# A change to a kernel

A Trainium2 kernel in raw Bass. Each change is traced through the code before it is run; then its result is given, and at the end why.

## The inputs

From the reference program:

~~~python
kernel_name = 'mk_vit_tower_cls_d2_tok_img1024_r4_52c7d8'
~~~

The reference program's inputs, by name, type and shape:

~~~text
x: float32 [16, 3, 96, 96]
cls_tok: float32 [1, 1, 256]
L0_tok_W_lin: float32 [256, 768]
L0_tok_b_lin: float32 [256]
L0_tok_class_token: float32 [1, 1, 256]
L0_tok_position_embeddings: float32 [1, 37, 256]
L0_attn_Wq: float32 [256, 1024]
L0_attn_Wk: float32 [256, 1024]
L0_attn_Wv: float32 [256, 1024]
L0_attn_Wg: float32 [256, 1024]
L0_attn_Wa: float32 [256, 16]
L0_attn_ba: float32 [16]
L0_attn_Wo: float32 [1024, 256]
L0_attn_gn_w: float32 [1024]
L0_attn_gn_b: float32 [1024]
L0_ffn_w_q: float32 [256, 512]
L0_ffn_w_k: float32 [256, 512]
L0_ffn_w_gate: float32 [256, 64]
L0_ffn_value_experts: float32 [8, 8, 256, 64]
L0_ffn_output_experts: float32 [8, 8, 64, 256]
L1_attn_key: float32 [512, 2, 256]
L1_attn_value: float32 [512, 2, 256]
L1_attn_mag_q: float32 []
L1_attn_dir_q: float32 [256, 256]
L1_attn_A_q: float32 [8, 256]
L1_attn_B_q: float32 [256, 8]
L1_attn_bias_q: float32 [256]
L1_attn_mag_v: float32 []
L1_attn_dir_v: float32 [256, 256]
L1_attn_A_v: float32 [8, 256]
L1_attn_B_v: float32 [256, 8]
L1_attn_bias_v: float32 [256]
L1_attn_k_w: float32 [256, 256]
L1_attn_k_b: float32 [256]
L1_attn_out_w: float32 [256, 256]
L1_attn_out_b: float32 [256]
L1_ffn_choice_w: float32 [8, 256]
L1_ffn_w1: float32 [8, 256, 512]
L1_ffn_w2: float32 [8, 512, 256]
~~~

## The kernel

This version passes the check below. Parts that the changes do not touch are left out, as marked.

~~~python
from contextlib import ExitStack
import numpy as np
import concourse.bass as bass
from concourse import mybir
F32 = mybir.dt.float32
F32R = mybir.dt.float32r
BF16 = mybir.dt.bfloat16
I32 = mybir.dt.int32
ALU = mybir.AluOpType
ACT = mybir.ActivationFunctionType
AXX = mybir.AxisListType.X
B, S, D = 16, 38, 256
T = B * S
HB, HT = B // 2, T // 2
# ... lines 15 to 17 left out
GMAX = 114
# ... lines 19 to 24 left out
E3, F3, CAP = 8, 512, S * 2 // 8
RC = 64
# ... lines 27 to 41 left out
CST = dict(ident=(0, 128), gn_block=(128, 128), ones=(256, 128), neg_upto=(384, 128), head_sel=(512, H0),
           pos_of=(530, S), image_of=(568, 6 * 8), iota=(664, CAP), desc=(673, E0))
NCST = 681
CSB = dict(ident=(0, 128), unseen_at=(128, 128), unseen=(256, 2 * GMAX + 76), causal=(560, 4 * GMAX),
           causal2=(1016, 4 * 76), same_pos=(1320, 512), other_image=(1832, 128), select=(1960, 4096))
PAD = 64 - S
NCSB = 6056
def psum_order():
    out = []
    add = lambda reader, *name: out.append((name, reader))
    halves = (0, 1)
    def norm(n):
        for hf in halves:
            add("dve", "mean", n, hf)
            add("dve", "meansq", n, hf)
    for hf in halves:
# ... lines 58 to 87 left out
    for hf in halves:
# ... lines 89 to 97 left out
        for hf in halves:
            add("act", "sel", j, hf)
    def value(j):
        for hf in halves:
# ... lines 102 to 105 left out
    for hf in halves:
# ... lines 107 to 155 left out
    for qd in range(4):
        add("dve", "pv2", qd)
    add("dve", "route")
    add("dve", "meansq3")
    add("act", "x_tok", 0)
    add("act", "x_tok", 1)
    add("dve", "probs_t")
    add("act", "x_tok", 2)
    add("dve", "rank_t")
    for g in BY_HALF:
        add("dve", "gather", g)
    for hf in halves:
        add("act", "scatter_t", hf)
    for e in range(E3 + 1):
        if e < E3:
            for f2 in range(2):
                add("act", "hid", e, f2)
        if e >= 1:
# ... lines 174 to 220 left out
def build(nc, io):
    with ExitStack() as ctx:
        def sem(name):
            return ctx.enter_context(nc.semaphore(name))
# ... lines 225 to 253 left out
        small_w = sb("small_w", [128, 128 + KC * WC + 4 * 512 + KC * RC])
        ident = cst[:, 0:128]
# ... lines 256 to 258 left out
        def constb(name):
            o, n = CSB[name]
            return csb[:, o:o + n]
# ... lines 262 to 276 left out
        cut = Cut(small_w)
# ... lines 278 to 281 left out
        choice3 = cut(KC * RC, "p (k n) -> p k n", k=KC)
        cut = Cut(region_x)
# ... lines 284 to 287 left out
        cut = Cut(region_x)
# ... lines 289 to 294 left out
        def by_group(piece):
            return (piece[:, 0:4 * GMAX], piece[:, 4 * GMAX:8 * GMAX], piece[:, 8 * GMAX:8 * GMAX + 4 * 76])
        head_sel = [a[:, 2 * T:2 * T + 8 * 128].rearrange("p (h j) -> p h j", h=8) for a in (act_hi, act_lo)]
        decay = by_group(cut(1216))
        att = by_group(cut(1216))
# ... lines 300 to 308 left out
        cut = Cut(region_x)
        q1, k1 = ([cut(T) for _ in range(2)] for _ in range(2))
        prob1 = [by_group(cut(1216)) for _ in range(2)]
        onehot_rows = region_x[0:64, cut.at:cut.at + T]
        ohwork = region_x[:, cut.at + T:cut.at + T + 384].rearrange("p (g n) -> p g n", g=6)
        prob1t = by_group(cut(1216))
# ... lines 315 to 325 left out
        cut = Cut(region_x)
# ... lines 327 to 334 left out
        cut = Cut(region_x)
        probs = cut(6 * E3, "p (g n) -> p g n", g=6)
        pwork = cut(6 * E3, "p (g n) -> p g n", g=6)
        psum3 = cut(6, "p (g n) -> p g n", g=6)
        pspread = cut(6 * 64, "p (g n) -> p g n", g=6)
        cut(6 * 64)
        pt = cut(2 * GMAX)
        x_space = cut(2 * S * S)
        ptt = cut(256)
        pick_space = region_x[:, cut.at:cut.at + 4 * 512]
        pick = cut(B * E3 * CAP)
        pickw = cut(B * E3 * CAP)
        y_tok = cut(B * D, "p (b n) -> p b n", b=B)
        x_tok = y_tok.rearrange("p b n -> p (b n)")[:, 0:6 * D].rearrange("p (g n) -> p g n", g=6)
        y_t = cut(KC * B * E3 * CAP, "p (k b e c) -> p k b e c", k=KC, b=B, e=E3)
        scatter_t = cut(T + PAD)
# ... lines 351 to 357 stand in the diff
        assert cut.at <= NX
        x_in = x_space[:, 0:KC * E3 * B * CAP].rearrange("p (k e b c) -> p k e b c", k=KC, e=E3, b=B)
        w_mlp = [cut(PIECE) for _ in range(3)] + [raw[:, i, :] for i in range(RAW)]
        assert cut.at <= NX
        onehot_hbm = nc.dram_tensor("onehot_rows", (64, T), F32, kind="Internal").ap()
        second = [(half[:, 0, 0:512], half[:, 0, 512:1024], half[:, 1, 0:512]) for half in (w_hi, w_lo)]
# ... lines 364 to 368 left out
        ring_all, ring = banks("ring", RING)
# ... lines 370 to 386 left out
        tiles_filled = sem("tiles_filled")
        act_evac = sem("act_evac")
        dve_evac = sem("dve_evac")
# ... lines 390 to 446 left out
        exp3_done = sem("exp3_done")
        shifted3 = sem("shifted3")
        spread_done = sem("spread_done")
        rank_done = sem("rank_done")
        pick_done = sem("pick_done")
        pickw_done = sem("pickw_done")
# ... lines 453 to 458 stand in the diff
        res_filled = sem("res_filled")
        res_done = sem("res_done")
        def filled(*name):
            return FILL_NO[name] + 1
        def evacuated(*name):
            return READ_NO[name][1]
        def bank(*name):
            if name in IN_ACC:
                return four[IN_ACC[name]]
            return ring[TILE_NO[name] % RING]
# ... lines 469 to 488 left out
        def _(sp):
# ... lines 490 to 500 left out
            def load_mask(j):
# ... lines 502 to 504 left out
                for par in range(2):
                    row = (2 * c + par) * E0 + e
                    sp.dma_start(chosen[j % MASKS][64 * par:64 * par + 64, :],
                                 onehot_hbm[row:row + 1, :].to_broadcast([64, T])).then_inc(chosen_loaded[j % MASKS], 16)
# ... lines 509 to 533 left out
            for m in range(2 * E3):
# ... lines 535 to 547 left out
        def _(pe):
            mm = nc.tensor.matmul
            next_tile = [0]
            def open_tile(*name):
                assert PSUM_TILES[next_tile[0]][0] == name, (PSUM_TILES[next_tile[0]], name)
                next_tile[0] += 1
                if name in IN_ACC:
                    return four[IN_ACC[name]]
                n = TILE_NO[name]
                if n >= RING:
                    before_it, reader = RING_TILES[n - RING]
                    if reader == "act":
                        pe.wait_ge(act_evac, evacuated(*before_it))
                    else:
                        pe.wait_ge(dve_evac, evacuated(*before_it))
                return ring[n % RING]
            def keep_busy(count, tile=None, numbers=None):
                left, right = numbers or (constb("ident"), constb("select")[:, 0:512])
# ... lines 566 to 568 left out
            def norm(n):
                if n == 0:
                    pe.wait_ge(mean_done, 1)
                for hf in range(2):
# ... lines 573 to 581 left out
                    p = open_tile("mean", n, hf)
# ... lines 583 to 590 left out
                    p = open_tile("meansq", n, hf)
# ... lines 592 to 600 left out
            def project(name, w, rhs, n_out=1):
                p = open_tile(*name)
# ... lines 603 to 659 left out
            def weighted0(l):
                pe.wait_ge(dve_evac, evacuated("v0", l // 4, 5))
                pe.wait_ge(dve_evac, evacuated("score0", l, 3))
                for hf in range(2):
                    p = open_tile("pv0", l, hf)
                    for gi, (t0, r) in enumerate(GRP):
                        for par in range(2):
                            if t0 // HT == hf:
# ... lines 668 to 671 left out
                                last = mm(p[64 * par:64 * par + 64, t0 - hf * HT:t0 - hf * HT + r],
                                          v0[l // 4][0:r, gi, hd:hd + 64], a[0:r, o:o + r],
                                          start=(l < C0 - 1 or gi in (0, 2)), stop=True,
                                          skip_group_check=True)
# ... lines 676 to 750 left out
            for hf in range(2):
                pe.wait_ge(gsq_done, l + hf + 1)
                mm(bank("pv0", l, hf)[:, 0:HT].rearrange("p (b s) -> p b s", s=S), const("gn_block"),
                   gsum[:, HB * hf:HB * hf + HB].unsqueeze(2).to_broadcast([128, HB, S]),
                   start=False, stop=True, skip_group_check=True).then_inc(centred, 1)
# ... lines 756 to 779 left out
            def score1(c, small):
# ... lines 781 to 788 left out
                for x, (t0, r) in enumerate(groups):
                    for par in range(2):
                        last = mm(p[par][0:r, x * r:(x + 1) * r], q1[c % 2][64 * par:64 * par + 64, t0:t0 + r],
                                  k1[c % 2][64 * par:64 * par + 64, t0:t0 + r], start=False, stop=True,
                                  skip_group_check=True)
# ... lines 794 to 869 left out
            for c in range(-1, C1):
                for e in range(E0):
# ... lines 872 to 894 left out
                    if c == 0 and e >= 4:
# ... lines 896 to 898 left out
                        p = open_tile("dora", w, kc)
                        mm(p[:, 0:D], lora[:, (2 * w) * D + kc * 128:(2 * w) * D + (kc + 1) * 128],
                           lora[:, (2 * w + 1) * D:(2 * w + 2) * D], start=True, stop=True).then_inc(tiles_filled, 1)
                    if c == 1 and e == 5:
                        pe.wait_ge(dora_sq, 4)
                        p = open_tile("fro")
                        pe.wait_ge(loaded["choice"], 16)
                        for kc in range(KC):
                            mm(p[:, 16:16 + E3], mean_set[:, :], choice3[:, kc, 0:E3], start=(kc == 0), stop=(kc == KC - 1))
# ... lines 908 to 923 left out
            def project2nd(mc, run):
                t0, n = RUN2[run]
                tiles = [(open_tile("q2", mc, run)[:, 0:n], wq2_hl), (open_tile("k2", mc, run)[:, 0:n], wk2_hl)]
# ... lines 927 to 937 left out
            def scores2(mc, j0):
                pe.wait_ge(act_evac, evacuated("k2", mc, 1))
                pe.wait_ge(dve_evac, evacuated("q2", mc, 1))
                p = [open_tile("score2", mc, j) for j in (j0, j0 + 1)]
                for i in range(2):
                    mm(p[i][:, 0:320], constb("ident"), constb("same_pos")[:, 0:320], start=True, stop=True)
                for quad in range(QUADS):
                    qd, sg = quad % 4, quad // 4
                    for i in range(2):
                        rows2 = slice(32 * (j0 + i), 32 * (j0 + i) + 32)
                        last = mm(p[i][32 * qd:32 * qd + 32, 64 * sg:64 * sg + 64],
                                  q2[rows2, mc, 32 * quad:32 * quad + 32],
                                  kpair[rows2, mc, quad].rearrange("p e t -> p (e t)"),
                                  start=False, stop=True, skip_group_check=True)
# ... lines 952 to 961 left out
            def values2(g):
                pe.wait_ge(dve_evac, evacuated("score2", 0, 1 if g < 2 else 3))
                p = open_tile("v2", g)
# ... lines 965 to 984 left out
            p = [open_tile("pv2", qd) for qd in range(4)]
            for _ in range(FILL2):
                mm(p[0][:, 320:512], constb("ident"), constb("select")[:, 0:192], start=True, stop=True)
# ... lines 988 to 1004 left out
            def residual(k):
                for p in range(2):
                    for kc in range(KC):
                        for t in range(2):
                            b = 4 * k + 2 * p + t
                            at = kc * T + b * S
# ... lines 1011 to 1016 stand in the diff
                for gi in BY_HALF[3 * hf:3 * hf + 3]:
                    t0, n = GRP[gi]
                    for kc in range(KC):
                        last = mm(route[0:n, gi * RC:(gi + 1) * RC], h[:, kc, t0:t0 + n], choice3[:, kc, :],
                                  start=(kc == 0), stop=(kc == KC - 1))
            last.then_inc(tiles_filled, 1)
            for hf in range(2):
                pe.wait_ge(squared, 6 + hf + 1)
                for gi in BY_HALF[3 * hf:3 * hf + 3]:
                    t0, n = GRP[gi]
                    for kc in range(KC):
                        last = mm(meansq[0:n, gi * RC:(gi + 1) * RC], sq[:, hf, kc, t0 - hf * HT:t0 - hf * HT + n],
                                  mean_set[:, 0:RC], start=(kc == 0), stop=(kc == KC - 1))
            last.then_inc(tiles_filled, 1)
            def tokens_of(g2):
                p = open_tile("x_tok", g2)
                for i in range(2):
                    t0, r = GRP[2 * g2 + i]
                    for kc in range(KC):
                        last = nc.tensor.transpose(p[0:r, i * D + kc * 128:i * D + (kc + 1) * 128],
                                                   h[:, kc, t0:t0 + r], ident)
# ... lines 1038 to 1041 left out
            p = open_tile("probs_t")
            pe.wait_ge(spread_done, 1)
            for gi, (_, r) in enumerate(GRP):
                for x in range(BLOCKS[gi]):
                    at = 32 * (FIRST_BLOCK[gi] + x)
                    last = mm(p[at:at + 32, 0:S], pspread[0:r, gi, 32 * x:32 * x + 32], const("pos_of")[0:r, :],
                              start=(gi in (0, 2) or x == 1), stop=(gi > 3 or gi in (1, 3) and x == 0))
            last.then_inc(tiles_filled, 1)
# ... lines 1050 to 1061 stand in the diff
            pe.wait_ge(act_evac, evacuated("x_tok", 2))
            for g in BY_HALF:
                t0, r = GRP[g]
                pe.wait_ge(pick_done, t0 // HT + 1)
                p = open_tile("gather", g) if g else first
                n = r // S * E3 * CAP
                at = t0 // S * E3 * CAP
                for kc in range(KC):
                    last = mm(p[:, kc * n:(kc + 1) * n], x_tok[0:r, g, kc * 128:(kc + 1) * 128],
                              pick[0:r, at:at + n], start=True, stop=True)
                last.then_inc(tiles_filled, 1)
            residual(3)
            pe.wait_ge(pickw_done, 1)
            for hf in range(2):
                p = open_tile("scatter_t", hf)
# ... lines 1077 to 1085 left out
            for e in range(E3 + 1):
                if e < E3:
                    m = 2 * e
                    pe.wait_ge(mlp_loaded[m % 6], 16 * (m // 6 + 1))
                    for f2 in range(2):
                        p = open_tile("hid", e, f2)
# ... lines 1092 to 1097 left out
                if e >= 1:
# ... lines 1099 to 1101 left out
                    p = open_tile("y", e - 1)
# ... lines 1103 to 1108 left out
            pe.wait_ge(dve_evac, evacuated("y", E3 - 1))
            def tokens(b2):
                p = open_tile("y_tok", b2)
                for i in range(2):
                    for kc in range(KC):
                        b = 2 * b2 + i
                        last = nc.tensor.transpose(p[0:72, i * D + kc * 128:i * D + (kc + 1) * 128],
                                                   y_t[:, kc, b, :, :].rearrange("p e c -> p (e c)"), ident)
                last.then_inc(tiles_filled, 1)
            def scattered(b2):
                pe.wait_ge(act_evac, evacuated("y_tok", b2))
                k, p = b2 // 2, b2 % 2
                for t in range(2):
                    b = 2 * b2 + t
                    last = mm(four[k][64 * t:64 * t + 64, D * p:D * p + D], scatter_t[0:72, b * S:b * S + 64],
                              y_tok[0:72, b, :], start=False, stop=True, skip_group_check=True)
# ... lines 1125 to 1134 left out
        def _(act):
# ... lines 1136 to 1146 left out
            def norm(n):
                if n != 1:
                    nc.scalar.preload_act_table_set("natural_log_exp_and_others")
                def squares(hf):
# ... lines 1151 to 1159 left out
                    if n:
                        act.wait_ge(tiles_filled, filled("meansq", n - 1, hf))
# ... lines 1162 to 1169 left out
                def root(hf, step):
# ... lines 1171 to 1173 left out
                    A(rstd[:, hf], log_var[:, hf], ACT.Exp, scale=-0.5).then_inc(rstd_done, 1)
# ... lines 1175 to 1200 left out
            for x in range(2):
                A(head_sel[x][0:64], const("head_sel")[0:64, 8 * x:8 * x + 8].unsqueeze(2).to_broadcast([64, 8, 128]),
                  ACT.Copy)
            act.wait_ge(loaded["csb"], 16)
            for x in range(2):
                A(head_sel[x][64:128], constb("unseen_at")[64:128, :].unsqueeze(1).to_broadcast([64, 8, 128]),
                  ACT.Copy)
                last = A(cum_t[64:128, x * HT:(x + 1) * HT], constb("unseen")[64:128, :], ACT.Copy)
# ... lines 1209 to 1283 left out
            def rstd_of(l):
# ... lines 1285 to 1288 left out
                A(gstd[l % 2], gstd[l % 2], ACT.Exp, scale=-0.5).then_inc(last_rstd_done, 1)
# ... lines 1290 to 1314 left out
            def exponential(c, i):
                pr = part1(prob1[c % 2], i)
                act.wait_ge(dve_evac, evacuated("score1", c, i))
                A(pr, pr, ACT.Exp, scale=64 ** -0.5).then_inc(exp1_done, 1)
# ... lines 1319 to 1406 left out
            def exponentials2(i):
                act.wait_ge(dve_evac, evacuated("score2", i // 4, i % 4 + 1))
                two = prob2_all[:, 320 * i:320 * i + 640]
                A(two, two, ACT.Exp, scale=HD2 ** -0.5).then_inc(exp2_done, 2)
# ... lines 1411 to 1433 left out
            for hf in range(2):
                act.wait_ge(out2_added, 2 * hf + 2)
                act.wait_ge(tiles_filled, filled("meansq", 2, hf))
                A(sq[:, hf], h[:, :, hf * HT:(hf + 1) * HT], ACT.Square).then_inc(squared, 1)
            act.wait_ge(var_done, 7)
            A(rstd3[0:GMAX], var3[0:GMAX], ACT.Ln).then_inc(act_step, 1)
            stepped[0] += 1
# ... lines 1441 to 1449 stand in the diff
                act.wait_ge(tiles_filled, filled("x_tok", g // 2))
                last = A(x_tok[0:r, g, :], bank("x_tok", g // 2)[0:r, D * (g % 2):D * (g % 2) + D], ACT.Identity,
                         bias=offset3[0:r, g:g + 1], scale=rstd3[0:r, g:g + 1])
                if g % 2:
                    last.then_inc(act_evac, 1)
# ... lines 1455 to 1459 left out
            for e in range(E3):
# ... lines 1461 to 1472 left out
        def _(dve):
            V = nc.vector
            stepped = [0]
            def settle(ins):
                ins.then_inc(dve_step, 1)
                stepped[0] += 1
                dve.wait_ge(dve_step, stepped[0])
            def norm(n, position_major=False):
# ... lines 1481 to 1485 left out
                for hf in range(2):
# ... lines 1487 to 1489 left out
                    V.tensor_tensor(hc[:, hf], h[:, :, hf * HT:(hf + 1) * HT],
                                    bank("mean", n, hf)[:, 0:HT].unsqueeze(1).to_broadcast([128, KC, HT]),
                                    ALU.subtract).then_inc(dve_evac, 1)
                    dve.wait_ge(tiles_filled, filled("meansq", n, hf))
                    v = log_var[:, hf]
                    V.tensor_tensor(v, bank("meansq", n, hf)[:, 0:HT], v, ALU.subtract).then_inc(dve_evac, 1)
                    dve.wait_ge(dve_evac, evacuated("meansq", n, hf))
                    V.tensor_scalar(v, v, 0.0, EPS, ALU.max, ALU.add).then_inc(var_done, 1)
                for hf in range(2):
                    dve.wait_ge(rstd_done, 2 * n + hf + 1)
                    dve.wait_ge(dve_evac, evacuated("mean", n, hf))
                    if position_major:
                        for kc in range(KC):
                            o = hn[:, kc, :].rearrange("p (s b) -> p b s", b=B)[:, hf * HB:(hf + 1) * HB, :]
                            last = V.tensor_tensor(o, images(hc[:, hf, kc]), images(rstd[:, hf]), ALU.mult)
                    else:
                        last = V.tensor_tensor(hn[:, :, hf * HT:(hf + 1) * HT], hc[:, hf],
                                               rstd[:, hf].unsqueeze(1).to_broadcast([128, KC, HT]), ALU.mult)
# ... lines 1508 to 1512 left out
            V.tensor_copy(tokadd[:, :, 0:1], cols("cls").unsqueeze(2))
            V.tensor_tensor(tokadd[:, :, 1:2], tokadd[:, :, 1:2], cols("class_tok").unsqueeze(2), ALU.add)
            for kc in range(KC):
                last = V.tensor_scalar(tokadd[:, kc, 2:S], tokadd[:, kc, 2:S], col("b_lin", kc), None, ALU.add)
            settle(last)
            for kc in range(KC):
                last = V.tensor_copy(h[:, kc, :].rearrange("p (b s) -> p b s", s=S)[:, :, 0:2],
                                     tokadd[:, kc, 0:2].unsqueeze(1).to_broadcast([128, B, 2]))
            last.then_inc(tok_added, 1)
            V.tensor_scalar(kb_even_odd[:, 0, :], cols("k_b"), col("even"), None, ALU.mult)
            V.tensor_scalar(kb_even_odd[:, 1, :], cols("k_b"), col("odd"), None, ALU.mult)
            V.tensor_scalar(half_b[:, :], cols("gn_b"), 0.5, None, ALU.mult)
            V.tensor_scalar(half_w[:, 0], cols("gn_w"), 0.5, None, ALU.mult)
            V.tensor_scalar(half_w[:, 1], cols("gn_w"), -0.5, None, ALU.mult)
            dve.wait_ge(tok_added, 1)
            for hf in range(2):
                for mc in range(KC):
# ... lines 1530 to 1532 left out
                    V.tensor_tensor(o, p[:, 0:HB * NP].rearrange("p (b s) -> p b s", s=NP),
                                    tokadd[:, mc, 2:S].unsqueeze(1).to_broadcast([128, HB, NP]),
# ... lines 1535 to 1537 left out
            def split_norm(n):
                for hf in range(2):
                    half = slice(hf * HT, (hf + 1) * HT)
                    dve.wait_ge(hn_hi_done, 2 * n + hf + 1)
                    V.tensor_tensor(hn_lo[:, :, half], hn[:, :, half], hn_hi[:, :, half].bitcast(F32),
                                    ALU.subtract).then_inc(hn_lo_done, 1)
# ... lines 1544 to 1547 left out
            both = ((GMAX, 0, 4), (76, 4, 6))
            for r, a, b in both:
                last = V.tensor_tensor(la[0:r, a:b, :],
                                       p[0:r, a * WC:b * WC].rearrange("p (g n) -> p g n", n=WC)[:, :, 0:16],
                                       rows[0:r, 0:16].unsqueeze(1).to_broadcast([r, b - a, 16]), ALU.add)
            last.then_inc(dve_evac, 1)
            dve.wait_ge(dve_evac, evacuated("la"))
            for r, a, b in both:
                last = V.scalar_tensor_tensor(la_abs[0:r, a:b, :], la[0:r, a:b, :], -1.0, la[0:r, a:b, :],
                                              ALU.mult, ALU.max)
# ... lines 1558 to 1566 left out
            for r, a, b in both:
# ... lines 1568 to 1572 left out
            def group_moments(l):
# ... lines 1574 to 1577 left out
                settle(V.tensor_tensor(v, mean, mean, ALU.mult))
                settle(V.tensor_tensor(v, gstat[l % 2][:, 16:32], v, ALU.subtract))
                V.tensor_scalar(v, v, 0.0, EPS, ALU.max, ALU.add).then_inc(gvar_done, 1)
            def group_factors(l):
# ... lines 1582 to 1585 left out
                settle(V.tensor_scalar(gscale[l % 2], gstd[l % 2], half_w[:, 0, l:l + 1], None, ALU.mult))
                if l == C0 - 1:
                    return
                settle(V.scalar_tensor_tensor(gshift[l % 2], gstat[l % 2][:, 0:16], -1.0, gscale[l % 2], ALU.mult, ALU.mult))
                settle(V.tensor_scalar(gshift[l % 2], gshift[l % 2], half_b[:, l:l + 1], None, ALU.add))
            for c in range(C0):
                if c == 0:
                    for hf in range(2):
                        dve.wait_ge(cum_hi_done, hf + 1)
                        low = cum_t[32:48, hf * HT:(hf + 1) * HT]
                        V.tensor_tensor(low, bank("cum_t", hf)[32:48, 0:HT], low.bitcast(F32),
                                        ALU.subtract).then_inc(dve_evac, 1)
# ... lines 1598 to 1602 left out
                if c < C0:
                    if c == 4:
                        v_tiles(1)
                    for i in range(4):
# ... lines 1607 to 1609 left out
                        V.scalar_tensor_tensor(dst[:, hf * HT:(hf + 1) * HT], tanh_qk[i], 1.0,
                                               bank(name, c, hf)[:, 0:HT], ALU.add, ALU.mult).then_inc(dve_evac, 1)
                if c >= 2:
# ... lines 1613 to 1615 left out
                    V.tensor_tensor(o, o, gscale[l % 2].unsqueeze(2).to_broadcast([128, B, S]),
                                    ALU.mult).then_inc(gn_scaled, 1)
# ... lines 1618 to 1626 left out
                if c < C0:
                    for i in range(4):
# ... lines 1629 to 1634 left out
                        V.scalar_tensor_tensor(part1(att, i), bank("score0", c, i)[0:r, 0:n], 0.25,
                                               part1(decay, i), ALU.mult, ALU.mult).then_inc(dve_evac, 1)
                if c >= 2:
# ... lines 1638 to 1641 left out
                    V.scalar_tensor_tensor(osb[l % 2], tanh_g[l % 3], 1.0, osb[l % 2], ALU.add,
                                           ALU.mult).then_inc(gn_gated, 1)
                if c >= 1:
                    group_moments(c - 1)
                if 2 <= c < C0 - 1:
# ... lines 1647 to 1650 left out
                    V.tensor_tensor(act_lo[:, o:o + T], osb[l % 2], act_hi[:, o:o + T].bitcast(F32),
                                    ALU.subtract).then_inc(og_lo_done, 1)
# ... lines 1653 to 1665 left out
            V.tensor_tensor(o, o, gscale[(l - 1) % 2].unsqueeze(2).to_broadcast([128, B, S]),
                            ALU.mult).then_inc(gn_scaled, 1)
            group_moments(l)
            dve.wait_ge(gn_shifted, l)
            V.scalar_tensor_tensor(gated(l - 1), tanh_g[(l - 1) % 3], 1.0, gated(l - 1), ALU.add,
                                   ALU.mult).then_inc(gn_gated, 1)
            group_factors(l)
            dve.wait_ge(gate_raised, 1)
            for hf in range(2):
                half = slice(hf * HT, (hf + 1) * HT)
                dve.wait_ge(centred, hf + 1)
                V.tensor_tensor(images(gated(l)[:, half]), images(bank("pv0", l, hf)[:, 0:HT]),
                                gscale[l % 2][:, HB * hf:HB * hf + HB].unsqueeze(2).to_broadcast([128, HB, S]),
                                ALU.mult).then_inc(dve_evac, 1)
                dve.wait_ge(dve_evac, evacuated("pv0", l, hf))
                V.scalar_tensor_tensor(gated(l)[:, half], gated(l)[:, half], half_b[:, l:l + 1], tanh_g[l % 3][:, half],
                                       ALU.add, ALU.mult).then_inc(gn_gated, 1)
            for hf in range(2):
                dve.wait_ge(og_hi_done, l + 1 + hf)
                half, out = slice(hf * HT, (hf + 1) * HT), slice(2 * T + hf * HT, 2 * T + (hf + 1) * HT)
                V.tensor_tensor(act_lo[:, out], gated(l)[:, half], act_hi[:, out].bitcast(F32),
                                ALU.subtract).then_inc(og_last_done, 1)
# ... lines 1688 to 1711 left out
            def score1(c, i):
# ... lines 1713 to 1719 left out
                V.tensor_tensor(part1(prob1[c % 2], i).rearrange("p (x j) -> p x j", x=n), p3,
                                nm.unsqueeze(2).to_broadcast([r, n, r]), ALU.add).then_inc(dve_evac, 1)
            def weights1(c, i):
# ... lines 1723 to 1729 left out
                V.tensor_tensor(sm, sm, gmax[0:r, g0_:g1_, 2 * c + i % 2], ALU.mult).then_inc(scale1_done, 1)
# ... lines 1731 to 1747 left out
            def values_transposed(c):
                for i, (r, a, b) in enumerate(both):
# ... lines 1750 to 1752 left out
                    V.tensor_tensor(vals[0:r, a:b, :].rearrange("p g (h k) -> p g h k", h=2),
                                    bank("vt1", c, i)[0:r, 0:128 * (b - a)].rearrange("p (g h k) -> p g h k", h=2, k=64),
                                    gmax[0:r, a:b, 2 * c:2 * c + 2].unsqueeze(3).to_broadcast([r, b - a, 2, 64]),
                                    ALU.mult).then_inc(dve_evac, 1)
            def low_half(c):
                for hf in range(2):
# ... lines 1759 to 1762 left out
                    V.tensor_tensor(gout_lo[:, half], bank("pv1", c, hf)[:, 0:HT], gout_hi[:, half],
                                    ALU.subtract).then_inc(dve_evac, 1)
            def mask(c, e):
# ... lines 1766 to 1771 left out
                V.tensor_tensor(act_hl[:, :, o:o + T], gout_hl, chosen[i % MASKS].unsqueeze(1).to_broadcast([128, 2, T]),
                                ALU.mult).then_inc(masked, 1)
            def low_part(n):
# ... lines 1775 to 1778 left out
                V.tensor_tensor(w_lo[:, n % SPLIT, 0:width], raw[:, n % RAW, 0:width],
                                w_hi[:, n % SPLIT, 0:width].bitcast(F32), ALU.subtract).then_inc(lo_done, 1)
# ... lines 1781 to 1786 left out
            for c in range(-1, C1):
                for e in range(E0):
# ... lines 1789 to 1803 left out
                    if c == 1 and e == 5:
                        V.memset(choice3[:, :, E3:E3 + 1], 1.0 / D)
                        dve.wait_ge(tiles_filled, filled("fro"))
                        V.tensor_tensor(choice3[:, :, 0:E3], choice3[:, :, 0:E3],
                                        bank("fro")[:, 16:16 + E3].unsqueeze(1).to_broadcast([128, KC, E3]), ALU.subtract)
# ... lines 1809 to 1825 left out
            V.memset(var3, 1.0)
            V.memset(ninth, -2.0).then_inc(ninth_set, 1)
            for i, (w, high, low) in enumerate(zip((dora_w[0], wk2, dora_w[1]), (wq2_hl[0], wk2_hl[0], wv2_hl[0]),
                                                   (wq2_hl[1], wk2_hl[1], wv2_hl[1]))):
                dve.wait_ge(second_hi_done, i + 1)
                V.tensor_tensor(low, w, high.bitcast(F32), ALU.subtract).then_inc(second_lo_done, 1)
# ... lines 1832 to 1838 left out
            for run, (t0, n) in enumerate(RUN2):
                dve.wait_ge(hn_hi_done, 4 + run + 1)
                V.tensor_tensor(hn_lo[:, :, t0:t0 + n], hn[:, :, t0:t0 + n], hn_hi[:, :, t0:t0 + n].bitcast(F32),
                                ALU.subtract).then_inc(hn_lo_done, 1)
            dve.wait_ge(dora_done, 1)
            def queries2(mc, run):
                t0, n = RUN2[run]
                dve.wait_ge(tiles_filled, filled("q2", mc, run))
                V.tensor_scalar(q2[:, mc, t0:t0 + n], bank("q2", mc, run)[:, 0:n], fro[:, 8:9],
                                col("bias_q", mc), ALU.mult, ALU.add).then_inc(dve_evac, 1)
            def shift2(i):
# ... lines 1850 to 1855 left out
                settle(V.tensor_reduce(nm.rearrange("p (i x) -> p i x", i=2), p4, AXX, ALU.max, negate=True))
                V.tensor_tensor(prob2_all[:, 320 * i:320 * i + 640].rearrange("p (i x j) -> p i x j", i=2, j=32), p4,
                                nm.rearrange("p (i x) -> p i x", i=2).unsqueeze(3).to_broadcast([128, 2, 10, 32]),
                                ALU.add).then_inc(dve_evac, 2)
            def sums2(i):
                dve.wait_ge(exp2_done, i + 2)
                rd = rden2[:, 10 * i:10 * i + 20]
                settle(V.tensor_reduce(rd, prob2_all[:, 320 * i:320 * i + 640].rearrange("p (x j) -> p x j", j=32),
                                       AXX, ALU.add))
                V.reciprocal(rd, rd).then_inc(rden2_done, 2)
# ... lines 1866 to 1886 left out
            for mc in range(KC):
                for qd in range(4):
# ... lines 1889 to 1892 left out
                    last = V.scalar_tensor_tensor(o, p[:, :, 1, :], col("odd"), o, ALU.mult, ALU.add)
                    last.then_inc(*((dve_evac, 1) if mc else (o2_odd_done, 1)))
            for hf in range(2):
                for mc in range(KC):
                    dve.wait_ge(out2_filled, 2 * hf + mc + 1)
                    p = four[2 * hf + mc]
                    hh = h[:, mc, hf * HT:(hf + 1) * HT].rearrange("p (b s) -> p s b", s=S)
# ... lines 1900 to 1980 stand in the diff
                dve.wait_ge(tiles_filled, filled("gather", g))
                n = r // S * E3 * CAP
                b0, b1 = t0 // S, (t0 + r) // S
                for kc in range(KC):
                    last = V.tensor_copy(x_in[:, kc, :, b0:b1, :].rearrange("p e b c -> p b e c"),
                                         bank("gather", g)[:, kc * n:(kc + 1) * n]
                                         .rearrange("p (b e c) -> p b e c", b=b1 - b0, e=E3))
                last.then_inc(dve_evac, 1)
            for e in range(E3):
# ... lines 1990 to 1997 left out
        def _(pool):
# ... lines 1999 to 2008 left out
            def settle(ins):
                ins.then_inc(pool_step, 1)
                stepped[0] += 1
                pool.wait_ge(pool_step, stepped[0])
            def split(n):
                width = PIECES[n][1]
                pool.wait_ge(hi_done, n + 1)
                G.tensor_tensor(w_lo[:, n % SPLIT, 0:width], raw[:, n % RAW, 0:width],
                                w_hi[:, n % SPLIT, 0:width].bitcast(F32), ALU.subtract).then_inc(lo_done, 1)
# ... lines 2018 to 2024 left out
            for c in range(C0):
                if c >= 2:
# ... lines 2027 to 2029 left out
                    G.tensor_tensor(o, o, gshift[l % 2].unsqueeze(2).to_broadcast([128, B, S]),
# ... lines 2031 to 2041 left out
            G.tensor_tensor(o, o, gshift[l % 2].unsqueeze(2).to_broadcast([128, B, S]), ALU.add).then_inc(gn_shifted, 1)
            for l in (C0 - 3, C0 - 2):
                pool.wait_ge(og_hi_done, l + 1)
                mine = slice(T * (l % 2), T * (l % 2) + T)
                G.tensor_tensor(act_lo[:, mine], osb[l % 2], act_hi[:, mine].bitcast(F32),
                                ALU.subtract).then_inc(og_lo_done, 1)
# ... lines 2048 to 2054 left out
            settle(G.tensor_tensor(fro[:, 6:8], fro[:, 4:6], exponents[:, 0:2], ALU.pow))
            settle(G.tensor_scalar(fro[:, 6:8], fro[:, 6:8], 1e-8, None, ALU.add))
            settle(G.tensor_tensor(fro[:, 6:8], fro[:, 6:8], exponents[:, 2:4], ALU.pow))
            mags = vec[:, VEC["mag_q"][0]:VEC["mag_q"][0] + 2]
            G.tensor_tensor(fro[:, 8:10], fro[:, 6:8], mags, ALU.mult).then_inc(dora_done, 1)
            sum_squares(2)
            for i in range(8):
                pool.wait_ge(rden2_done, i + 1)
                p3 = prob2[i].rearrange("p (x j) -> p x j", j=32)
                G.tensor_tensor(p3, p3, rden2[:, 10 * i:10 * i + 10].unsqueeze(2).to_broadcast([128, 10, 32]),
                                ALU.mult).then_inc(prob2_scaled, 1)
            pool.wait_ge(pick_done, 2)
            pool.wait_ge(dve_evac, evacuated("rank_t"))
            G.tensor_tensor(pickw[0:GMAX, :].rearrange("p (a c) -> p a c", c=CAP),
                            pick[0:GMAX, :].rearrange("p (a c) -> p a c", c=CAP),
                            ptt[0:GMAX, 0:128].unsqueeze(2).to_broadcast([GMAX, 128, CAP]),
                            ALU.mult).then_inc(pickw_done, 1)
def constants():
    f = np.zeros((128, NCST), np.float32)
    b = np.zeros((128, NCSB), np.float32)
    def put(a, table, name, v):
        o, n = table[name]
        a[:v.shape[0], o:o + n] = v.reshape(v.shape[0], -1)
    i = np.arange(128)
    put(f, CST, "ident", np.eye(128))
# ... lines 2080 to 2086 left out
    put(f, CST, "image_of", np.stack([t[:, None] // S + b0 - 4 * q == np.arange(8)[None] for b0, q in zip(first, FIRST_BLOCK)], 1))
    put(f, CST, "iota", np.tile(np.arange(1, CAP + 1), (128, 1)))
    put(f, CST, "desc", np.tile(E0 - np.arange(E0), (128, 1)))
    put(b, CSB, "ident", np.eye(128))
# ... lines 2091 to 2109 left out
    put(b, CSB, "other_image", np.repeat(1024.0 * other, E3, 1))
# ... lines 2111 to 2114 left out
    put(b, CSB, "select", sel.reshape(64, -1))
# ... lines 2116 to 2133 left out
def lay_out(i):
# ... lines 2135 to 2159 left out
    out = {
# ... lines 2161 to 2166 left out
        "mlp": np.concatenate([w for e in range(E3) for w in (
# ... lines 2168 to 2171 left out
        "choice": feat(np.pad(g["L1_ffn_choice_w"].T, ((0, 0), (0, RC - E3)))),
# ... lines 2173 to 2185 left out
~~~

## The check

Each version is built for the chip and then run in the instruction-level simulator with its race detector on. The run must end, and the outputs must be finite and agree with the reference within bounds. A version can fail by a data race, a semaphore race, a deadlock, NaN or inf, wrong values, a read of memory that it has not written, or a refusal by the build. The simulator fills memory that was never written with NaN and refuses most reads of bytes that still belong to an earlier tile.

## Change 1, to the kernel above

~~~diff
--- before.py
+++ after.py
@@ -351,7 +351,8 @@
         hid = [cut(4 * B * CAP) for _ in range(2)]
         cut(2 * HT * KC)
         res = pick_space.rearrange("p (k n) -> p k n", k=4)
-        top8, next8, ninth = (cut(8) for _ in range(3))
+        top8, ninth = (cut(8) for _ in range(2))
+        cut(8)
         rest8, rest9, taken, slot = (cut(S) for _ in range(4))
         mean3, var3, rstd3, offset3 = (cut(6) for _ in range(4))
         cut(S * S - 24 - 4 * S - 24)
@@ -453,6 +454,7 @@
         stored = sem("stored")
         gout_hi_done = sem("gout_hi_done")
         ninth_set = sem("ninth_set")
+        rank_turned = sem("rank_turned")
         offset3_done = sem("offset3_done")
         warm_done = sem("warm_done")
         mean_done = sem("mean_done")
@@ -1011,6 +1013,8 @@
                             mm(four[k][64 * t:64 * t + 64, D * p + 128 * kc:D * p + 128 * kc + 128],
                                h_all[:, at:at + 64], ident, start=(p == 0 and kc == 0), stop=True, skip_group_check=True)
             route, meansq = open_tile("route"), open_tile("meansq3")
+            for p in (route, meansq):
+                mm(p[:, 4 * RC:6 * RC], constb("ident"), constb("select")[:, 0:2 * RC], start=True, stop=True)
             pe.wait_ge(dve_evac, evacuated("fro"))
             for hf in range(2):
                 pe.wait_ge(out2_added, 2 * hf + 2)
@@ -1050,12 +1054,13 @@
             tokens_of(2)
             p = open_tile("rank_t")
             residual(1)
-            pe.wait_ge(dve_evac, evacuated("probs_t"))
-            mm(p[0:GMAX, 0:128], pt[:, 0:GMAX], ident, start=True, stop=True)
             mm(p[0:GMAX, 128:256], constb("ident")[0:GMAX, 0:GMAX], constb("other_image")[0:GMAX, :],
-               start=False, stop=True, skip_group_check=True)
+               start=True, stop=True, skip_group_check=True)
             pe.wait_ge(rank_done, 1)
             mm(p[0:GMAX, 128:256], pt[:, GMAX:2 * GMAX], ident, start=False, stop=True,
+               skip_group_check=True).then_inc(rank_turned, 1)
+            pe.wait_ge(dve_evac, evacuated("probs_t"))
+            mm(p[0:GMAX, 0:128], pt[:, 0:GMAX], ident, start=True, stop=True,
                skip_group_check=True).then_inc(tiles_filled, 1)
             residual(2)
             first = open_tile("gather", 0)
@@ -1441,9 +1446,7 @@
             act.wait_ge(act_step, stepped[0])
             A(rstd3[0:GMAX], rstd3[0:GMAX], ACT.Exp, scale=-0.5).then_inc(rstd_done, 1)
             act.wait_ge(shifted3, 1)
-            for r, a, b in ((GMAX, 0, 4), (76, 4, 6)):
-                last = A(pwork[0:r, a:b, :], pwork[0:r, a:b, :], ACT.Exp)
-            last.then_inc(exp3_done, 1)
+            A(pwork[0:GMAX], pwork[0:GMAX], ACT.Exp).then_inc(exp3_done, 1)
             act.wait_ge(offset3_done, 1)
             for g in range(6):
                 r = GRP[g][1]
@@ -1900,81 +1903,65 @@
                     V.scalar_tensor_tensor(hh, p[:, 0:HT].rearrange("p (s b) -> p s b", b=HB), col("out_b", mc), hh,
                                            ALU.add, ALU.add).then_inc(out2_added, 1)
             dve.wait_ge(tiles_filled, filled("route"))
-            by_group = lambda p, a, b: p[:, a * RC:b * RC].rearrange("p (g n) -> p g n", n=RC)
+            by_group = lambda p: p[0:GMAX, 0:6 * RC].rearrange("p (g n) -> p g n", n=RC)
             p = bank("route")
-            for r, a, b in both:
-                last = V.tensor_reduce(psum3[0:r, a:b, 0], by_group(p[0:r], a, b)[:, :, 0:E3], AXX, ALU.max)
+            last = V.tensor_reduce(psum3[0:GMAX, :, 0], by_group(p)[:, :, 0:E3], AXX, ALU.max)
             settle(last)
-            for r, a, b in both:
-                V.tensor_tensor(pwork[0:r, a:b, :], by_group(p[0:r], a, b)[:, :, 0:E3],
-                                psum3[0:r, a:b, :].to_broadcast([r, b - a, E3]), ALU.subtract)
-            for r, a, b in both:
-                last = V.tensor_copy(mean3[0:r, a:b], by_group(p[0:r], a, b)[:, :, E3])
+            V.tensor_tensor(pwork[0:GMAX, :, :], by_group(p)[:, :, 0:E3],
+                            psum3[0:GMAX, :, :].to_broadcast([GMAX, 6, E3]), ALU.subtract)
+            last = V.tensor_copy(mean3[0:GMAX], by_group(p)[:, :, E3])
             last.then_inc(dve_evac, 1)
             dve.wait_ge(dve_evac, evacuated("route"))
             dve.wait_ge(ninth_set, 1)
-            for r, a, b in both:
-                last = V.tensor_tensor(offset3[0:r, a:b], mean3[0:r, a:b], mean3[0:r, a:b], ALU.mult)
+            last = V.tensor_tensor(offset3[0:GMAX], mean3[0:GMAX], mean3[0:GMAX], ALU.mult)
             settle(last)
             dve.wait_ge(tiles_filled, filled("meansq3"))
-            for r, a, b in both:
-                last = V.tensor_tensor(var3[0:r, a:b], by_group(bank("meansq3")[0:r], a, b)[:, :, 0],
-                                       offset3[0:r, a:b], ALU.subtract)
+            last = V.tensor_tensor(var3[0:GMAX], by_group(bank("meansq3"))[:, :, 0],
+                                   offset3[0:GMAX], ALU.subtract)
             last.then_inc(dve_evac, 1)
             dve.wait_ge(dve_evac, evacuated("meansq3"))
             V.tensor_scalar(var3[0:GMAX], var3[0:GMAX], 0.0, EPS, ALU.max, ALU.add).then_inc(var_done, 1)
             dve.wait_ge(rstd_done, 7)
-            for r, a, b in both:
-                last = V.tensor_tensor(pwork[0:r, a:b, :], pwork[0:r, a:b, :],
-                                       rstd3[0:r, a:b].unsqueeze(2).to_broadcast([r, b - a, E3]), ALU.mult)
+            last = V.tensor_tensor(pwork[0:GMAX, :, :], pwork[0:GMAX, :, :],
+                                   rstd3[0:GMAX].unsqueeze(2).to_broadcast([GMAX, 6, E3]), ALU.mult)
             last.then_inc(shifted3, 1)
-            for r, a, b in both:
-                last = V.scalar_tensor_tensor(offset3[0:r, a:b], mean3[0:r, a:b], -1.0, rstd3[0:r, a:b],
-                                              ALU.mult, ALU.mult)
+            last = V.scalar_tensor_tensor(offset3[0:GMAX], mean3[0:GMAX], -1.0, rstd3[0:GMAX],
+                                          ALU.mult, ALU.mult)
             last.then_inc(offset3_done, 1)
             dve.wait_ge(exp3_done, 1)
-            for r, a, b in both:
-                last = V.tensor_reduce(psum3[0:r, a:b, 0], pwork[0:r, a:b, :], AXX, ALU.add)
+            last = V.tensor_reduce(psum3[0:GMAX, :, 0], pwork[0:GMAX, :, :], AXX, ALU.add)
             settle(last)
-            for r, a, b in both:
-                last = V.reciprocal(psum3[0:r, a:b, :], psum3[0:r, a:b, :])
+            last = V.reciprocal(psum3[0:GMAX, :, :], psum3[0:GMAX, :, :])
             settle(last)
-            for r, a, b in both:
-                last = V.tensor_tensor(probs[0:r, a:b, :], pwork[0:r, a:b, :],
-                                       psum3[0:r, a:b, :].to_broadcast([r, b - a, E3]), ALU.mult)
+            last = V.tensor_tensor(probs[0:GMAX, :, :], pwork[0:GMAX, :, :],
+                                   psum3[0:GMAX, :, :].to_broadcast([GMAX, 6, E3]), ALU.mult)
             settle(last)
             image_of = const("image_of").rearrange("p (g b) -> p g b", g=6)
-            for r, a, b in both:
-                n, images_of = b - a, 8 if a == 0 else 4
-                last = V.tensor_tensor(pspread[0:r, a:b, 0:images_of * E3].rearrange("p g (b e) -> p g b e", e=E3),
-                                       probs[0:r, a:b, :].unsqueeze(2).to_broadcast([r, n, images_of, E3]),
-                                       image_of[0:r, a:b, 0:images_of].unsqueeze(3).to_broadcast([r, n, images_of, E3]),
-                                       ALU.mult)
-            last.then_inc(spread_done, 1)
+            V.tensor_tensor(pspread[0:GMAX].rearrange("p g (b e) -> p g b e", e=E3),
+                            probs[0:GMAX].unsqueeze(2).to_broadcast([GMAX, 6, 8, E3]),
+                            image_of[0:GMAX].unsqueeze(3).to_broadcast([GMAX, 6, 8, E3]),
+                            ALU.mult).then_inc(spread_done, 1)
             dve.wait_ge(tiles_filled, filled("probs_t"))
-            p = bank("probs_t")
-            V.tensor_copy(pt[:, 0:GMAX].rearrange("p (i s) -> p i s", i=3),
-                          p[:, 0:S].unsqueeze(1).to_broadcast([128, 3, S])).then_inc(dve_evac, 1)
-            dve.wait_ge(dve_evac, evacuated("probs_t"))
-            p_be = pt[:, 0:S]
+            p_be = bank("probs_t")[:, 0:S]
             settle(V.max(out=top8, in_=p_be))
             settle(V.match_replace(out=rest8, in_to_replace=top8, in_values=p_be, imm_value=-1.0))
-            settle(V.max(out=next8, in_=rest8))
-            dve.wait_ge(ninth_set, 1)
-            settle(V.tensor_copy(ninth[:, 0:1], next8[:, 0:1]))
+            settle(V.tensor_reduce(ninth[:, 0:1], rest8, AXX, ALU.max))
             settle(V.match_replace(out=rest9, in_to_replace=ninth, in_values=rest8, imm_value=-1.0))
             settle(V.tensor_scalar(taken, rest9, 0.0, None, ALU.is_lt))
             settle(V.tensor_tensor_scan(slot, const("ones")[:, 0:S], taken, 0.0, ALU.mult, ALU.add))
             V.tensor_tensor(pt[:, GMAX:2 * GMAX].rearrange("p (i s) -> p i s", i=3),
                             slot.unsqueeze(1).to_broadcast([128, 3, S]), taken.unsqueeze(1).to_broadcast([128, 3, S]),
                             ALU.mult).then_inc(rank_done, 1)
-            dve.wait_ge(tiles_filled, filled("rank_t"))
+            V.tensor_copy(pt[:, 0:GMAX].rearrange("p (i s) -> p i s", i=3),
+                          p_be.unsqueeze(1).to_broadcast([128, 3, S])).then_inc(dve_evac, 1)
+            dve.wait_ge(rank_turned, 1)
             for hf in range(2):
                 mine = slice(64 * hf, 64 * hf + 64)
                 last = V.tensor_tensor(pick[0:GMAX, :].rearrange("p (a c) -> p a c", c=CAP)[:, mine, :],
                                        bank("rank_t")[0:GMAX, 128:256][:, mine].unsqueeze(2).to_broadcast([GMAX, 64, CAP]),
                                        const("iota")[0:GMAX, :].unsqueeze(1).to_broadcast([GMAX, 64, CAP]), ALU.is_equal)
                 last.then_inc(pick_done, 1)
+            dve.wait_ge(tiles_filled, filled("rank_t"))
             V.tensor_copy(ptt[0:GMAX, 0:128], bank("rank_t")[0:GMAX, 0:128]).then_inc(dve_evac, 1)
             for g in BY_HALF:
                 t0, r = GRP[g]
~~~

### Trace

1. Hunks in order.
   - `next8` goes; `ninth` takes its columns, and a bare `cut(8)` keeps the total.
   - New semaphore `rank_turned`.
   - PE: one filler matmul each into `route` and `meansq3`, columns 4*64:6*64.
   - PE `rank_t`: the `other_image` matmul (columns 128:256) comes first with `start=True`, then the rank matmul with `rank_turned`, then the `pt` transpose (columns 0:128) with `tiles_filled`.
   - ACT: one Exp over `pwork[0:GMAX]`.
   - DVE: the two row-group loops become single 114-row, 6-group instructions. `p_be` is read from PSUM, `ninth` comes from a reduce, the `pt` copy moves after `rank_done`, the `pick` loop waits on `rank_turned`, and the wait for `filled("rank_t")` moves below it.

2. Does the space sum change? `top8`, `ninth` and the bare cut make 3*8 = 24 columns, as the three old names did. Later names keep their addresses. `ninth` alone moves down 8 columns, to old `next8`. Its early `V.memset(ninth, -2.0)` now falls there; the earlier views of those bytes are in left-out lines, so nothing can be concluded from them.

3. Who writes rows 76..113 of groups 4 and 5 in `route` before DVE reads them? The filler `mm(p[:, 4 * RC:6 * RC], constb("ident"), constb("select")[:, 0:2 * RC], start=True, stop=True)` writes all 128 partitions of columns 256:384. `select` is put from `sel.reshape(64, -1)` over a zero array, so rows 64..127 are zero. The group matmuls then overwrite rows 0..75 with `start=(kc == 0)`. By the Trainium skill's PSUM page, `first_mm` clears bits and not data, so rows 76..113 stay zero. This closes the unwritten read for both tiles.

4. What do the padding rows compute? Max 0, `pwork` 0, mean 0, variance 0 - 0, then clamped plus EPS. `rstd3` is finite, Exp(0) = 1, the sum is 8 and the probability 1/8. `pspread` is used as `pspread[0:r, gi, ...]` with r = 76 there, so padding rows never reach `probs_t`. Also, `x_tok` uses `[0:r]`. The extra image columns 32:64 of groups 4 and 5 are written and not multiplied when only the first block is used. Values close.

5. The ACT Exp covers `pwork[0:GMAX]`, 6*8 columns, all written by the 114-row subtract and multiply, with `shifted3` after it on DVE. `exp3_done` still reaches 1. Legal and ordered.

6. Rank chain on DVE. `V.max` and `match_replace` read `bank("probs_t")[:, 0:S]` after `filled("probs_t")`; each has one PSUM tensor input. `rest8` reduces to its maximum, which is the first entry of the old `next8`. `ninth[:, 1:8]` keeps -2.0, which matches nothing in `rest8` (values at least -1). The removed `dve.wait_ge(ninth_set, 1)` has an earlier twin after the route evacuation on the same engine, so that wait still precedes. The bank is released by the `pt` copy, the last reader, so `dve_evac` for `probs_t` still comes before that for `rank_t`, as the order table has it.

7. Can it deadlock? PE: the `other_image` matmul needs nothing new. It waits for `rank_done`, which DVE gives after `probs_t` is filled. It then issues the rank matmul, which raises `rank_turned`, and waits on `evacuated("probs_t")`, which DVE gives by the `pt` copy before its own wait on `rank_turned`. Then `filled("rank_t")` follows. No cycle is seen.

8. Accumulation in `rank_t`. Matmul 1 has `start=True` on columns 128:256, rows 0..113; bits are set. Matmul 2 has `start=False` and adds. Matmul 3, `mm(p[0:GMAX, 0:128], pt[:, 0:GMAX], ident, start=True, ...)`, clears the bank's bits but leaves the data of 128:256. No later matmul adds there, so the sums are right.

9. Is matmul 3 ordered with the `pick` reads? DVE:
   `dve.wait_ge(rank_turned, 1)` then `V.tensor_tensor(pick..., bank("rank_t")[0:GMAX, 128:256]...)` twice.
   PE after `rank_turned`: `pe.wait_ge(dve_evac, evacuated("probs_t"))`, then matmul 3 into `p[0:GMAX, 0:128]`.
   Both columns 0:128 and 128:256 are 1024 bytes of one row in the same tile, so one 2 KiB bank, and rows 0..113 lie in the same four quadrants.
   The only thing PE waits for is the `pt` copy, which DVE issues before either `pick` instruction. Nothing makes matmul 3 wait for `pick_done`, and DVE does not wait for matmul 3 before reading: its `filled("rank_t")` wait now stands after the loop.

10. Could timing separate them? Trip hf = 0 reads 64 columns, each broadcast 9 times, 576 elements per row; hf = 1 the same again. With the `pt` copy complete, PE may issue matmul 3 at once, and DVE may start `pick` once `rank_turned` is 1. Both events fall next to each other, so matmul 3 writes while `pick` reads. The Trainium skill's PSUM page says a TensorE write and a VectorE read of one bank and quadrant at once collide even on disjoint columns, and that guarding must go by bank and quadrant. Before the change both matmuls preceded the single `tiles_filled` that DVE awaited; that cover is gone.

11. Remaining place: Pool's `pickw` waits for `pick_done` 2 and `evacuated("rank_t")`, and `ptt` is copied after `filled("rank_t")`. These hold. `rank_turned` has one increment and one wait, so no semaphore race shows.

12. Weighing: padding rows, values, the bank bits and the semaphore chain close. The one open place is matmul 3 against the `pick` reads in the `rank_t` bank, unordered on every schedule. The forecast is a PSUM bank conflict reported as a data race.

Verdict before the run: it fails with a data race (chance of passing: 9 in 100).

### Result

The version failed with a data race.

~~~text
PsumBankConflict: PSUM bank conflict (core 0): DVE READ(ring) and the earlier PE WRITE(ring) both use PSUM bank 2, partitions 0-31, and nothing orders them: the earlier instruction is PE instruction #2373 and engine DVE is only synchronized with PE instructions through #2372.
Prior Instruction I-3218 :  PE Matmult wait:S[dve_evac]>=226 out=[dt.float32@ring_set+1024:[[2048, 114], [1, 128]]] in=[dt.float32@cst_set:[[681, 128], [1, 128]], dt.float32@region_x_set+870:[[20500, 128], [1, 114]]] start_tensor_calc=True stop_tensor_calc=True tile_size=(128, 128) tile_position=(0, 0)  update:S[tiles_filled]++1
Current Instruction I-5781 : DVE TensorTensor wait:S[rank_turned]>=1 out=[dt.float32@region_x_set+4242:[[20500, 114], [1, 576]]] in=[dt.float32@ring_set+1152:[[2048, 114], [1, 64], [0, 9]], dt.float32@cst_set+664:[[681, 114], [0, 64], [1, 9]]] op=AluOpType.is_equal  update:S[pick_done]++1
~~~

## Trying a fix

Steps 9 and 10 found this: PE #2373 is the `pt` transpose into bank 2, and the DVE read at `ring_set+1152` is the first `pick`, covered only through #2372. PE must wait for `pick_done` 2; hoisting DVE's `filled("rank_t")` wait would undo the early `pick`.

~~~diff
--- before.py
+++ after.py
@@ -1061,4 +1061,5 @@
                skip_group_check=True).then_inc(rank_turned, 1)
             pe.wait_ge(dve_evac, evacuated("probs_t"))
+            pe.wait_ge(pick_done, 2)
             mm(p[0:GMAX, 0:128], pt[:, 0:GMAX], ident, start=True, stop=True,
                skip_group_check=True).then_inc(tiles_filled, 1)
~~~

Both `pick` reads now end before the transpose touches their bank, and the `ptt` copy still follows `tiles_filled`. DVE needs only `rank_turned` to raise `pick_done`, and PE raises that before the new wait, so no cycle arises. `pick_done` stops at 2, and no count changes. The remaining risk is a fault behind the first one, in the early memset of the moved `ninth` or the padding rows; the run reached `pick`, which makes that unlikely. Chance of passing: 91 in 100.

The patched version passed the check.

The run confirms the added wait: both `pick` reads end before the `pt` transpose touches their bank; it was not run on a chip. It cures the fault. Given up is the possible overlap of `residual(2)`, queued behind the transpose on PE, with both `pick` instructions, and of the half-0 gathers with the second. The gather loop's `pe.wait_ge(pick_done, t0 // HT + 1)` is now already met. No other printed place needs mending.

## Why change 1 failed

The deciding rule is the Trainium skill's PSUM page: guard by bank and quadrant, since disjoint columns still collide. Before the change one `tiles_filled`, raised after the last `rank_t` matmul, covered the bank before any read. On a chip an overlap raises `PSUM_COLLISION` and readers mostly get wrong data, so a run there would go wrong when the two overlap (not run).

The trace in hindsight. The forecast was right, and step 9 decided it. Step 10's "so matmul 3 writes while `pick` reads" goes too far: the code shows that the two are unordered and may overlap, not that they do on any given run. The patched version keeps the padding rows, the PSUM reads of `probs_t` and the `ninth` reduce, so the check accepted them there.

To carry over. When a semaphore is raised earlier to release a reader of part of a PSUM tile, check whether the producer still writes that bank and quadrant afterwards, in any column, and what makes that write wait for the reader or the reader wait for it.
